# A change to a kernel

A Trainium2 kernel in raw Bass. Each change is traced through the code before it is run; then its result is given, and at the end why.

## The inputs

From the reference program:

~~~python
kernel_name = 'mk_decoder_preln_d1_seqx_r4_3bfc90'
~~~

The reference program's inputs, by name, type and shape:

~~~text
x: float32 [8, 256, 256]
ctx_1024: float32 [8, 256, 256]
L0_attn_in_proj_w: float32 [1160, 256]
L0_attn_conv_w: float32 [640, 4]
L0_attn_conv_b: float32 [640]
L0_attn_dt_bias: float32 [8]
L0_attn_A_log: float32 [8]
L0_attn_D: float32 [8]
L0_attn_ssm_norm_w: float32 [512]
L0_attn_out_proj_w: float32 [256, 512]
L0_attn_rms_w: float32 [256]
L0_attn_fc1_w: float32 [2048, 256]
L0_attn_fc2_w: float32 [256, 1024]
L0_xattn_igate_w: float32 [4, 768]
L0_xattn_igate_b: float32 [4]
L0_xattn_fgate_w: float32 [4, 768]
L0_xattn_fgate_b: float32 [4]
L0_xattn_out_w: float32 [256]
L0_ffn_w_gate: float32 [704, 256]
L0_ffn_w_up: float32 [704, 256]
L0_ffn_w_down: float32 [256, 704]
~~~

## The kernel

This version passes the check below. Parts that the changes do not touch are left out, as marked.

~~~python
from contextlib import ExitStack
import concourse.bass as bass
from concourse import mybir
F32 = mybir.dt.float32
I32 = mybir.dt.int32
BF16 = mybir.dt.bfloat16
ALU = mybir.AluOpType
ACT = mybir.ActivationFunctionType
AX = mybir.AxisListType
P = 128
B, S, D = 8, 256, 256
C = S // P
T = B * C
KD = D // P
DI = 2 * D
NH, HD, NS = 8, 64, 64
CONV = 4
NCH = (DI + 2 * NS) // P
DIN = 2 * DI + 2 * NS + NH
HM = 4 * D
KM = HM // P
XH, XD = 4, 64
FF = 704
KF = -(-FF // P)
GU_ROWS = 2 * FF // P
FFN_W = GU_ROWS * D + KD * FF
QB = 16
LN_EPS = 1e-5
GRID = 1.5 * 2.0 ** 22
SHRINK = 1.0 - 2.0 ** -22
MASKED = -1e30
LEAD = 8
COUNTS = {
# ... lines 34 to 47 left out
def row(buf, i):
    return buf[:, bass.ds(i, 1), :].rearrange("p o c -> p (o c)")
def inner(ap, n):
    return ap.unsqueeze(len(ap.shape)).to_broadcast([*ap.shape, n])
def middle(ap, n):
    return ap.unsqueeze(1).to_broadcast([ap.shape[0], n, ap.shape[1]])
def carry(eng, m):
    eng.sem_inc(m.carried, 1)
def depth_of(stages):
    return max(lag for _, lag in stages)
def step(units, stages, s):
    for stage, lag in stages:
        if 0 <= s - lag < units:
            stage(s - lag, (s - lag) % 2)
# ... lines 62 to 77 left out
def pipelines(eng, units, stages, next_units, next_stages, begin, overlap):
    depth = depth_of(stages) if stages else 0
    if stages:
        for s in range(depth):
            step(units, stages, s)
        steady(eng, units, stages, depth, min(units, begin))
        for s in range(min(units, begin), begin):
            step(units, stages, s)
    for s in range(overlap):
        step(units, stages, begin + s)
        step(next_units, next_stages, s)
    steady(eng, next_units, next_stages, overlap, next_units)
    for s in range(next_units, next_units + overlap):
        step(next_units, next_stages, s)
# ... lines 92 to 107 left out
def build(nc, a, out, stop=None):
    ctx = ExitStack()
    with ctx:
        scope = [ctx]
        def sb(name, shape, dt=F32):
            return scope[-1].enter_context(nc.sbuf_tensor(name, shape, dt))
        def plain(names):
            return {n: ctx.enter_context(nc.semaphore(n)) for n in names.split()}
# ... lines 116 to 119 left out
        ps = ctx.enter_context(nc.psum_tensor("ps", [P, 8, 512], F32))
# ... lines 121 to 164 left out
        def allot_mamba(m):
# ... lines 166 to 172 left out
            m.decay_from_start = sb("decay_from_start", [P, T, NH])
        phase(allot_mamba, (project,), (time_steps,), (scan_and_mlp,), (gates,))
        phase(mixer_and_ffn)
def constants(pool, m, filled, selected):
# ... lines 177 to 186 left out
    def diagonal(t):
        return pool.affine_select(out=t, in_=t, pattern=[[-1, P]], compare_op=ALU.not_equal, fill=1.0,
                                  base=0, channel_multiplier=1)
# ... lines 190 to 200 left out
def project(m):
# ... lines 202 to 210 left out
    PAD = CONV - 1
# ... lines 212 to 219 left out
    ORDER = [4, 0, 1, 2, 3]
    TAPS = [(m.conv_w, "conv_w"), (m.conv_b, "conv_b"), (m.head_c, "head_c")]
    m.LATER = [(m.norm_w, "norm_w"), (m.rms_w, "rms_w"), (m.w_out, "w_out"), (m.w_fc1, "w_fc1"),
               (m.gate_w, "gate_w"), (m.gate_b, "gate_b"), (m.out_w, "out_w")]
    with nc.Block() as block:
        @block.sync
        def _(sp):
            src = m.a["x"].rearrange("(t p) d -> p t d", p=P)
            def load_x(b, p):
                sp.wait_ge(x_in[p], LEAD + 8 * b - 8 * p)
                here = bass.ds(C * b, C)
                sp.dma_start(m.x_res[:, here, :], src[:, here, :]).then_inc(x_in[p], 16)
            pipeline(sp, B, [(load_x, 0)])
            for dst, name in m.LATER:
                sp.dma_start(dst[:], m.a[name]).then_inc(m.later_in, 16)
# ... lines 235 to 287 left out
        def _(pool):
            constants(pool, m, t["filled"], t["selected"])
            def rstds(b, p):
                pool.wait_ge(s["ln_mv"], LEAD + b + 1)
                carry(pool, m)
                pool.tensor_scalar(ve[:, p, :], mv[:, p, :, 1], LN_EPS, None, ALU.add).then_inc(s["ln_ve"], 1)
                pool.wait_ge(s["ln_ve"], LEAD + b + 1)
                pool.tensor_tensor(rstd[:, p, :], ve[:, p, :], m.minus_half[:, 0:C], ALU.pow).then_inc(s["ln_rstd"], 1)
            pipeline(pool, B, [(rstds, 0)])
        @block.tensor
        def _(pe):
            for count in m.to_raise:
                pe.sem_inc(count, LEAD)
            def turn_u(b, p):
                pe.wait_ge(s["u_ready"], LEAD + b + 1)
                pe.wait_ge(s["uT_ready"], LEAD + b)
                for k in range(KD):
                    for c in range(C):
                        last = pe.transpose(bank[0][:, k * S + c * P:k * S + (c + 1) * P],
                                            u_st[:, p, c, k * P:(k + 1) * P], m.ident[:])
                last.then_inc(s["u_read"], 1)
            def channels(b, p):
                pe.wait_ge(t["w_in_in"], 16 * KD)
                pe.wait_ge(s["uT_ready"], LEAD + b + 1)
                for k, ch in enumerate(ORDER):
                    n, r = NCH * b + k, (NCH * p + k) % 2
                    pe.wait_ge(s["xpad_ready"], LEAD + n - 1)
                    w0 = DI + ch * P
                    for kk in range(KD):
                        last = pe.matmul(bank[1 + r][:, 0:S], w_in[:, kk, w0:w0 + P], uT[:, p, kk, :],
                                         start=(kk == 0), stop=(kk == KD - 1))
                    last.then_inc(s["xbc_ps"], 1)
            def rows(b, p):
                pe.wait_ge(s["dt_saved"], LEAD + b)
                for c in range(C):
                    pe.wait_ge(s["z_saved"], LEAD + C * b + c - 1)
                    for kk in range(KD):
                        here, first, final = uT[:, p, kk, c * P:(c + 1) * P], kk == 0, kk == KD - 1
                        last_dt = pe.matmul(bank[7][:, c * NH:(c + 1) * NH], here, w_in[:, kk, DIN - NH:DIN],
                                            start=first, stop=final)
                        last = pe.matmul(bank[3 + c][:], here, w_in[:, kk, 0:DI], start=first, stop=final)
                    last.then_inc(s["z_ps"], 1)
                last_dt.then_inc(s["dt_ps"], 1)
            def score(b, p):
                pe.wait_ge(s["silu_ready"], LEAD + NCH * b + 1)
                pe.wait_ge(s["g_saved"], LEAD + b)
                pe.matmul(bank[6][:, 0:S], bF[:, p, 0:P], cF[:, p, :], start=True, stop=True)
                pe.matmul(bank[6][:, S:S + P], bF[:, p, P:S], cF[:, p, P:S], start=True,
                          stop=True).then_inc(s["g_ps"], 1)
            def turn_x(c):
                def stage(b, p):
                    n = C * b + c
                    pe.wait_ge(s["silu_ready"], LEAD + NCH * b + NCH)
                    pe.wait_ge(s["xs_saved"], LEAD + n)
                    for k in range(DI // P):
                        last = pe.transpose(bank[5][:, k * P:(k + 1) * P], xF[:, p, k, c * P:(c + 1) * P], m.ident[:])
                    last.then_inc(s["xsT_ps"], 1)
                return stage
            pe.wait_ge(t["selected"], 1)
            pipeline(pe, B, [(channels, 2), (score, 3), (rows, 2), (turn_x(0), 3), (turn_u, 1), (turn_x(1), 3)])
        @block.scalar
        def _(act):
# ... lines 350 to 355 left out
            def turned(b, p):
                act.wait_ge(s["u_read"], LEAD + b + 1)
                act.wait_ge(s["z_ps"], LEAD + C * (b - 1))
                act.activation(uT[:, p, :, :].rearrange("p k t -> p (k t)"), bank[0][:], ACT.Copy)\
                   .then_inc(s["uT_ready"], 1)
# ... lines 361 to 364 left out
            def pad(k):
# ... lines 366 to 370 left out
                return stage
            def silu(k):
                def stage(b, p):
                    act.wait_ge(s["conv_ready"], LEAD + NCH * b + k + 1)
                    ch = ORDER[k]
                    if k == 0:
                        act.wait_ge(s["g_ps"], LEAD + b - 1)
                        act.activation(bF[:, p, :], conv[0:NS, p, k, :], ACT.Silu, bias=m.conv_b[0:NS, ch:ch + 1])
                        act.activation(cF[:, p, :], conv[NS:P, p, k, :], ACT.Silu,
                                       bias=m.conv_b[NS:P, ch:ch + 1]).then_inc(s["silu_ready"], 1)
                    else:
                        if k == 1:
                            act.wait_ge(s["xsT_ps"], LEAD + C * (b - 1))
                        act.activation(xF[:, p, ch, :], conv[:, p, k, :], ACT.Silu,
                                       bias=m.conv_b[:, ch:ch + 1]).then_inc(s["silu_ready"], 1)
                return stage
# ... lines 387 to 392 left out
            def save_x(c):
# ... lines 394 to 397 left out
                return stage
            both = [stage for k in range(NCH) for stage in ((pad(k), 2), (silu(k), 3))]
            pipeline(act, B, [*both, (gate(0), 2), (gate(1), 2), (save_x(0), 3), (turned, 1), (save_x(1), 3),
                              (keep, 1)])
def time_steps(m):
    nc, sb, bank = m.nc, m.sb, m.bank
    W = T * NH
    flat = lambda t: t[:].rearrange("p t h -> p (t h)")
    neg_a = sb("neg_a", [P, NH])
    work = [sb(f"sp{k}", [P, W]) for k in range(4)]
    s = m.plain("ts_dve ts_act ts_pe")
    with nc.Block() as block:
        @block.vector
        def _(dve):
            steps = softplus_steps(dve, s["ts_dve"], s["ts_act"], flat(m.dt), flat(m.dt_raw), work, 1.0)
            dve.wait_ge(s["ts_act"], 2)
            dve.tensor_scalar(neg_a[:], neg_a[:], -1.0, None, ALU.mult).then_inc(s["ts_dve"], 1)
            dve.wait_ge(s["ts_dve"], steps + 1)
            dve.tensor_tensor(m.da[:], m.dt[:], middle(neg_a[:], T), ALU.mult).then_inc(s["ts_dve"], 1)
            m.da_at = steps + 2
        @block.tensor
        def _(pe):
            pe.wait_ge(s["ts_dve"], m.da_at)
            pe.matmul(bank[0][:, 0:W], m.gt[:], flat(m.da), start=True, stop=True)
            pe.matmul(bank[1][:, 0:W], m.le[:], flat(m.da), start=True, stop=True).then_inc(s["ts_pe"], 1)
        @block.scalar
        def _(act):
            act.wait_ge(s["ts_dve"], 1)
            act.activation(work[1][:], work[0][:], ACT.Exp, scale=-1.0).then_inc(s["ts_act"], 1)
            act.activation(neg_a[:], m.head_c[:, 1, :], ACT.Exp).then_inc(s["ts_act"], 1)
            act.wait_ge(s["ts_pe"], 1)
            act.activation(flat(m.decay_to_end), bank[0][:, 0:W], ACT.Exp)
            act.activation(flat(m.decay_from_start), bank[1][:, 0:W], ACT.Exp)
def softplus_steps(dve, done, exp_done, out, x, work, sign, before=0):
    absx, e, s2, acc = (w[:] for w in work)
    n = 0
    def step(ins):
        nonlocal n
        n += 1
        ins.then_inc(done, 1)
        dve.wait_ge(done, before + n)
    step(dve.scalar_tensor_tensor(absx, x, -1.0, x, ALU.mult, ALU.max))
    dve.wait_ge(exp_done, 1)
    step(dve.tensor_scalar(s2, e, 2.0, None, ALU.add))
    step(dve.reciprocal(acc, s2))
    step(dve.tensor_tensor(e, e, acc, ALU.mult))
    step(dve.tensor_tensor(s2, e, e, ALU.mult))
    TERMS = 8
    step(dve.tensor_scalar(acc, s2, 1.0 / (2 * TERMS + 1), None, ALU.mult))
    for k in range(TERMS - 1, 0, -1):
        step(dve.scalar_tensor_tensor(acc, acc, 1.0 / (2 * k + 1), s2, ALU.add, ALU.mult))
    step(dve.scalar_tensor_tensor(acc, acc, 1.0, e, ALU.add, ALU.mult))
    step(dve.tensor_scalar(absx, x, sign, 0.0, ALU.mult, ALU.max))
    step(dve.scalar_tensor_tensor(out, acc, 2.0, absx, ALU.mult, ALU.add))
    if sign < 0:
        step(dve.tensor_scalar(out, out, -1.0, None, ALU.mult))
    return n
class Quantiser:
    def __init__(self, dve, done, name, sb, width, lifted=None):
        self.dve, self.done, self.lifted = dve, done, lifted
        self.nb = width // QB
        self.lift = 0.0 if lifted is None else GRID
        self.v = sb(f"{name}_v", [P, width])
        self.g = sb(f"{name}_g", [P, width])
        self.amax = sb(f"{name}_amax", [P, self.nb])
        self.scale = sb(f"{name}_scale", [P, self.nb])
        self.inv = sb(f"{name}_inv", [P, self.nb])
    STEPS = 9
    STEPS_AWAY = 8
    def step(self, k, unit, x):
        dve, done = self.dve, self.done
        away = self.lifted is not None
        blocks = lambda t: t.rearrange("p (n q) -> p n q", q=QB)
        v, g, amax, scale, inv = self.v[:], self.g[:], self.amax[:], self.scale[:], self.inv[:]
        base = LEAD + (self.STEPS_AWAY if away else self.STEPS) * unit
        if away and k == 5:
            return
        if k > 0 and not (away and k == 6):
            dve.wait_ge(done, base + (k if k <= 5 or not away else k - 1))
        if k == 0:
            dve.tensor_reduce(amax, blocks(x), AX.X, ALU.max, apply_absolute_value=True).then_inc(done, 1)
        elif k == 1:
            dve.tensor_scalar(scale, amax, 1.0 / 6.0, 1e-12, ALU.mult, ALU.max).then_inc(done, 1)
        elif k == 2:
            dve.reciprocal(inv, scale).then_inc(done, 1)
        elif k == 3:
            dve.scalar_tensor_tensor(blocks(v), inner(inv, QB), SHRINK, blocks(x), ALU.mult, ALU.mult).then_inc(done, 1)
        elif k == 4:
            dve.tensor_scalar(g.bitcast(I32), v.bitcast(I32), 0x7F800000, None, ALU.bitwise_and).then_inc(done, 1)
        elif k == 5:
            dve.tensor_scalar(g, g, 1.0, GRID, ALU.max, ALU.mult).then_inc(done, 1)
        elif k == 6:
            if away:
                dve.wait_ge(self.lifted, LEAD + unit + 1)
            dve.scalar_tensor_tensor(v, g, self.lift, v, ALU.add, ALU.add).then_inc(done, 1)
        elif k == 7:
            dve.scalar_tensor_tensor(v, g, self.lift, v, ALU.add, ALU.subtract).then_inc(done, 1)
        else:
            dve.scalar_tensor_tensor(blocks(x), blocks(v), -1.0, inner(scale, QB), ALU.mult, ALU.mult).then_inc(done, 1)
def scan_and_mlp(m):
    nc, sb, bank = m.nc, m.sb, m.bank
    ramp = sb("ramp", [P, C, NH, P])
    E = sb("E", [P, 2, C, NH * P])
    dtx = sb("dtx", [P, 2, C, DI])
    edtx = sb("edtx", [P, 2, DI])
    g01 = sb("g01", [P, 2, P])
    dx = sb("dx", [P, C, DI])
    yg = sb("yg", [P, 2, C, DI])
    ygT = sb("ygT", [P, C, DI])
    xn = sb("xn", [P, C, D])
    junk2 = sb("junk2", [P, D], BF16)
    ms = sb("ms", [P, 2, C])
    rs = sb("rs", [P, 2, C])
    ms2 = sb("ms2", [P, 2, C])
    rs2 = sb("rs2", [P, 2, C])
    s = m.counts["scan"]
    t = m.plain("weights_scaled")
    heads = lambda ap: ap.rearrange("p (h c) -> p h c", h=NH)
    over_z = carver(m.zs[:].rearrange("p t e -> p (t e)"))
    over_x = carver(m.xs[:].rearrange("p t e -> p (t e)"))
    PAIRS = KM // 2
    w_fc2 = over_z("w_fc2", [P, KM, D])
    m.ffn_w = over_z("ffn_w", [P, FFN_W])
    gate = over_x("gate", [P, 2, 2 * S])
    hid = over_x("hid", [P, 2, KM, S])
    q = over_x("q", [P, C, D])
    qT = over_x("qT", [P, KD * S])
    kT = over_x("kT", [P, 2, KD, S])
    q_st = sb("q_st", [P, C, 6])
    q_mv = sb("q_mv", [P, C, 2])
    q_ve = sb("q_ve", [P, C])
    q_rstd = sb("q_rstd", [P, C])
    g = m.counts["mlp"]
    l = m.plain("ffn_w_in fc2_in")
    UNIT = FFN_W // B
    wq = Quantiser(nc.vector, g["wq_step"], "wq", over_z, UNIT)
    k_in = (g["k_in0"], g["k_in1"])
    BEGIN, OVERLAP = B + 2, 5
    SCANNED = LEAD + C * B
    with nc.Block() as block:
        @block.sync
        def _(sp):
            sp.wait_ge(s["yg_ready"], SCANNED)
            sp.dma_start(w_fc2, m.a["w_fc2"]).then_inc(l["fc2_in"], 16)
            sp.dma_start(m.ffn_w, m.a["ffn_w"]).then_inc(l["ffn_w_in"], 16)
            def load_k(b, p):
                sp.wait_ge(g["gates_ps"], LEAD + b - 1)
                sp.dma_start(kT[:, p, :, :], m.a["ctxT"][:, :, bass.ds(b * S, S)]).then_inc(k_in[p], 16)
            scan_stages = []
            mlp_stages = [(load_k, 0)]
            pipelines(sp, B, scan_stages, B, mlp_stages, BEGIN, OVERLAP)
        @block.gpsimd
        def _(pool):
            def ramps(b, p):
                for c in range(C):
                    n = C * b + c
                    pool.wait_ge(s["seg_ps"], LEAD + 2 * (n - 1))
                    pool.tensor_tensor(ramp[:, c, :, :], inner(row(m.da, n), P), middle(m.le[:], NH), ALU.mult)\
                        .then_inc(s["ramp_ready"], 1)
                pool.wait_ge(s["y_ps"], LEAD + C * (b - 1))
                pool.tensor_copy(g01[:, p, :], row(m.scores, b)[:, P:2 * P]).then_inc(s["g01_ready"], 1)
            def skips(b, p):
                for c in range(C):
                    n = C * b + c
                    pool.wait_ge(s["y_sum"], LEAD + n - 1)
                    pool.tensor_tensor(heads(dx[:, c, :]), heads(row(m.xs, n)), inner(m.head_c[:, 2, :], HD), ALU.mult)\
                        .then_inc(s["dx_ready"], 1)
            def norm_gate(b, p):
                pool.wait_ge(s["ms_ready"], LEAD + C * (b + 1))
                carry(pool, m)
                pool.tensor_scalar(ms[:, p, :], ms[:, p, :], 1.0 / DI, LN_EPS, ALU.mult, ALU.add).then_inc(s["ms_mean"], 1)
                pool.wait_ge(s["ms_mean"], LEAD + b + 1)
                pool.wait_ge(s["u2_ready"], LEAD + b - 1)
                pool.tensor_tensor(rs[:, p, :], ms[:, p, :], m.minus_half[:, 0:C], ALU.pow).then_inc(s["rs_ready"], 1)
            def norm_sum(b, p):
                pool.wait_ge(s["ms2_ready"], LEAD + C * (b + 1))
                carry(pool, m)
                pool.tensor_scalar(ms2[:, p, :], ms2[:, p, :], 1.0 / D, LN_EPS, ALU.mult, ALU.add)\
                    .then_inc(s["ms2_mean"], 1)
                pool.wait_ge(s["ms2_mean"], LEAD + b + 1)
                pool.tensor_tensor(rs2[:, p, :], ms2[:, p, :], m.minus_half[:, 0:C], ALU.pow).then_inc(s["rs2_ready"], 1)
            def rstds(b, p):
                pool.wait_ge(g["q_mv_ready"], LEAD + b + 1)
                carry(pool, m)
                pool.tensor_scalar(q_ve[:], q_mv[:, :, 1], LN_EPS, None, ALU.add).then_inc(g["q_ve_ready"], 1)
                pool.wait_ge(g["q_ve_ready"], LEAD + b + 1)
                pool.tensor_tensor(q_rstd[:], q_ve[:], m.minus_half[:, 0:C], ALU.pow).then_inc(g["q_rstd_ready"], 1)
            def add_mamba(b, p):
                pool.wait_ge(s["u2_ready"], LEAD + b + 1)
                carry(pool, m)
                here = bass.ds(C * b, C)
                pool.tensor_tensor(m.x_res[:, here, :], m.x_res[:, here, :], m.u_res[:, here, :], ALU.add)\
                    .then_inc(g["x_u"], 1)
            scan_stages = [(ramps, 0), (skips, 1), (norm_gate, 2), (norm_sum, 4)]
            mlp_stages = [(add_mamba, 0), (rstds, 1)]
            pipelines(pool, B, scan_stages, B, mlp_stages, BEGIN, OVERLAP)
        @block.tensor
        def _(pe):
            def decays(b, c):
                n = C * b + c
                pe.wait_ge(s["ramp_ready"], LEAD + n + 1)
                for half in range(2):
                    pe.wait_ge(s["seg_read"], LEAD + 2 * n + half - 1)
                    pe.matmul(bank[half][:], m.gt[:],
                              ramp[:, c, 4 * half:4 * half + 4, :].rearrange("p h t -> p (h t)"),
                              start=True, stop=True).then_inc(s["seg_ps"], 1)
            def turn(b, p, c):
                n = C * b + c
                pe.wait_ge(s["yg_ready"], LEAD + n + 1)
                pe.wait_ge(s["ygT_ready"], LEAD + n)
                for k in range(DI // P):
                    last = pe.transpose(bank[5][:, k * P:(k + 1) * P], yg[:, p, c, k * P:(k + 1) * P], m.ident[:])
                last.then_inc(s["ygT_ps"], 1)
            def project_out(b, c):
                n = C * b + c
                pe.wait_ge(t["weights_scaled"], 1)
                pe.wait_ge(s["ygT_ready"], LEAD + n + 1)
                if c == 0:
                    pe.wait_ge(s["u2_ready"], LEAD + b)
                for k in range(DI // P):
                    last = pe.matmul(bank[6][:, c * D:(c + 1) * D], ygT[:, c, k * P:(k + 1) * P], m.w_out[:, k, :],
                                     start=(k == 0), stop=(k == DI // P - 1))
                last.then_inc(s["o_ps"], 1)
            def mix(b, p, c):
                n = C * b + c
                pe.wait_ge(s["m_ready"], LEAD + n + 1)
                pe.wait_ge(s["dtx_ready"], LEAD + b + 1)
                pe.wait_ge(s["y_sum"], LEAD + n - 1)
                for h in range(NH):
                    last = pe.matmul(bank[2 + c][:, h * HD:(h + 1) * HD], E[:, p, c, h * P:(h + 1) * P],
                                     dtx[:, p, c, h * HD:(h + 1) * HD], start=True, stop=True)
                if c == 1:
                    pe.wait_ge(s["edtx_ready"], LEAD + b + 1)
                    pe.wait_ge(s["g01_ready"], LEAD + b + 1)
                    pe.wait_ge(s["off_ready"], LEAD + b)
                    last = pe.matmul(bank[4][:], g01[:, p, :], edtx[:, p, :], start=True, stop=True)
                last.then_inc(s["y_ps"], 1)
            def turn_xn(b, p):
                pe.wait_ge(s["xn_ready"], LEAD + b + 1)
                pe.wait_ge(s["xnT_ready"], LEAD + b)
                for k in range(KD):
                    for c in range(C):
                        last = pe.transpose(bank[7][:, k * S + c * P:k * S + (c + 1) * P],
                                            xn[:, c, k * P:(k + 1) * P], m.ident[:])
                last.then_inc(s["xnT_ps"], 1)
            def fc1(b, pair):
                n, r = PAIRS * b + pair, pair % 2
                pe.wait_ge(s["xnT_ready"], LEAD + b + 1)
                pe.wait_ge(s["seg_read"], LEAD + 2 * C * B)
                pe.wait_ge(s["y_sum"], LEAD + C * B)
                pe.wait_ge(g["hid_ready"], LEAD + n - 1)
                for half, base in ((0, 0), (2, HM)):
                    for i in range(2):
                        col = base + (2 * pair + i) * P
                        for kk in range(KD):
                            last = pe.matmul(bank[half + r][:, i * S:(i + 1) * S], m.w_fc1[:, kk, col:col + P],
                                             row(m.xnT, b)[:, kk * S:(kk + 1) * S], start=(kk == 0), stop=(kk == KD - 1))
                last.then_inc(g["fc1_ps"], 1)
            def fc2(b, p):
                pe.wait_ge(l["fc2_in"], 16)
                pe.wait_ge(s["off_ready"], LEAD + B)
                pe.wait_ge(s["ygT_ready"], LEAD + C * B)
                pe.wait_ge(g["hid_ready"], LEAD + PAIRS * (b + 1))
                pe.wait_ge(g["x1_ready"], LEAD + C * b)
                for c in range(C):
                    for k in range(KM):
                        last = pe.matmul(bank[4 + c][:, 0:D], hid[:, p, k, c * P:(c + 1) * P], w_fc2[:, k, :],
                                         start=(k == 0), stop=(k == KM - 1))
                    last.then_inc(g["fc2_ps"], 1)
            def turn_q(b, p):
                pe.wait_ge(g["q_ready"], LEAD + b + 1)
                pe.wait_ge(g["qT_kept"], LEAD + b)
                pe.wait_ge(s["u2_ready"], LEAD + B)
                for k in range(KD):
                    for c in range(C):
                        last = pe.transpose(bank[6][:, k * S + c * P:k * S + (c + 1) * P], q[:, c, k * P:(k + 1) * P],
                                            m.ident[:])
                last.then_inc(g["qT_ps"], 1)
            def gates(b, p):
                pe.wait_ge(g["qT_ready"], LEAD + b + 1)
                pe.wait_ge(k_in[p], LEAD + 8 * b + (16 - 8 * p))
                pe.wait_ge(g["gates_saved"], LEAD + b)
                pe.wait_ge(s["xnT_ready"], LEAD + B)
                for c in range(C):
                    for k in range(KD):
                        pe.matmul(bank[7][:, c * 2 * XH:(c + 1) * 2 * XH], qT[:, k * S + c * P:k * S + (c + 1) * P],
                                  m.gate_w[:, k, :], start=(k == 0), stop=False)
                    for k in range(KD):
                        last = pe.matmul(bank[7][:, c * 2 * XH:(c + 1) * 2 * XH], kT[:, p, k, c * P:(c + 1) * P],
                                         m.gate_kv[:, k, :], start=False, stop=(k == KD - 1))
                last.then_inc(g["gates_ps"], 1)
            scan_stages = [ (lambda b, p: turn(b, p, 0), 2), (lambda b, p: decays(b, 0), 0), (lambda b, p: mix(b, p, 0), 1), (lambda b, p: turn(b, p, 1), 2), (lambda b, p: project_out(b, 0), 2), (lambda b, p: decays(b, 1), 0), (lambda b, p: mix(b, p, 1), 1), (lambda b, p: project_out(b, 1), 2), (turn_xn, 5)]
            mlp_stages = [ (lambda b, p: fc1(b, 0), 0), (lambda b, p: fc1(b, 1), 0), (turn_q, 2), (lambda b, p: fc1(b, 2), 0), (lambda b, p: fc1(b, 3), 0), (fc2, 1), (gates, 2)]
            pipelines(pe, B, scan_stages, B, mlp_stages, BEGIN, OVERLAP)
        @block.scalar
        def _(act):
            def decays(b, p, c):
                n = C * b + c
                act.wait_ge(s["y_ps"], LEAD + n - 3)
                for half in range(2):
                    act.wait_ge(s["seg_ps"], LEAD + 2 * n + half + 1)
                    act.activation(E[:, p, c, 512 * half:512 * (half + 1)], bank[half][:], ACT.Exp)\
                       .then_inc(s["seg_read"], 1)
            def squares(b, p, c):
                n = C * b + c
                act.wait_ge(s["yg_ready"], LEAD + n + 1)
                act.wait_ge(s["o_ps"], LEAD + n - 1)
                if c == 0:
                    act.wait_ge(s["rs_ready"], LEAD + b - 1)
                act.activation(ygT[:, c, :], yg[:, p, c, :], ACT.Square, accum_out=ms[:, p, c:c + 1])\
                   .then_inc(s["ms_ready"], 1)
            def turned(b, c):
                n = C * b + c
                act.wait_ge(s["ygT_ps"], LEAD + n + 1)
                act.wait_ge(s["ms_ready"], LEAD + n + 1)
                act.activation(ygT[:, c, :], bank[5][:], ACT.Copy).then_inc(s["ygT_ready"], 1)
            def squares2(b, p):
                act.wait_ge(s["u2_ready"], LEAD + b + 1)
                act.wait_ge(s["rs2_ready"], LEAD + b - 1)
                for c in range(C):
                    n = C * b + c
                    act.wait_ge(s["ms2_ready"], LEAD + n)
                    carry(act, m)
                    act.activation(junk2[:], row(m.u_res, n), ACT.Square,
                                   accum_out=ms2[:, p, c:c + 1]).then_inc(s["ms2_ready"], 1)
            def normed(b, p):
                act.wait_ge(s["rs2_ready"], LEAD + b + 1)
                act.wait_ge(s["xnT_ps"], LEAD + b)
                carry(act, m)
                for c in range(C):
                    last = act.activation(xn[:, c, :], row(m.u_res, C * b + c), ACT.Copy, scale=rs2[:, p, c:c + 1])
                last.then_inc(s["xn_ready"], 1)
            def turned_xn(b, p):
                act.wait_ge(s["xnT_ps"], LEAD + b + 1)
                carry(act, m)
                act.activation(row(m.xnT, b), bank[7][:], ACT.Copy).then_inc(s["xnT_ready"], 1)
            def silu(b, pair):
                n, r = PAIRS * b + pair, pair % 2
                act.wait_ge(s["yg_ready"], SCANNED)
                act.wait_ge(g["fc1_ps"], LEAD + n + 1)
                act.wait_ge(g["hid_ready"], LEAD + n - 1)
                act.activation(gate[:, r, :], bank[2 + r][:], ACT.Silu).then_inc(g["gate_ready"], 1)
            def turned_q(b, p):
                act.wait_ge(g["qT_ps"], LEAD + b + 1)
                act.wait_ge(g["gates_ps"], LEAD + b)
                act.activation(qT[:], bank[6][:], ACT.Copy).then_inc(g["qT_ready"], 1)
                act.activation(row(m.xnT, b), bank[6][:], ACT.Copy).then_inc(g["qT_kept"], 1)
            scan_stages = [ (lambda b, p: squares(b, p, 0), 2), (lambda b, p: turned(b, 0), 2), (lambda b, p: decays(b, p, 0), 0), (lambda b, p: squares(b, p, 1), 2), (lambda b, p: turned(b, 1), 2), (lambda b, p: decays(b, p, 1), 0), (turned_xn, 6), (squares2, 4), (normed, 5)]
            mlp_stages = [ (lambda b, p: silu(b, 0), 0), (lambda b, p: silu(b, 1), 0), (turned_q, 2), (lambda b, p: silu(b, 2), 0), (lambda b, p: silu(b, 3), 0)]
            pipelines(act, B, scan_stages, B, mlp_stages, BEGIN, OVERLAP)
        @block.vector
        def _(dve):
            def inputs(b, p):
                dve.wait_ge(s["y_ps"], LEAD + C * (b - 1))
                for c in range(C):
                    last = dve.tensor_tensor(heads(dtx[:, p, c, :]), heads(row(m.xs, C * b + c)),
                                             inner(row(m.dt, C * b + c), HD), ALU.mult)
                last.then_inc(s["dtx_ready"], 1)
                dve.wait_ge(s["dtx_ready"], LEAD + b + 1)
                dve.tensor_tensor(heads(edtx[:, p, :]), heads(dtx[:, p, 0, :]),
                                  inner(row(m.decay_to_end, C * b), HD), ALU.mult).then_inc(s["edtx_ready"], 1)
            def masks(b, p, c):
                n = C * b + c
                dve.wait_ge(s["seg_read"], LEAD + 2 * (n + 1))
                g = row(m.scores, b)[:, 0:P] if c == 0 else row(m.scores, b)[:, 2 * P:3 * P]
                e = heads(E[:, p, c, :])
                dve.tensor_tensor(e, e, middle(g, NH), ALU.mult).then_inc(s["m_ready"], 1)
            def outputs(b, p, c):
                n = C * b + c
                dve.wait_ge(s["y_ps"], LEAD + n + 1)
                dve.wait_ge(s["dx_ready"], LEAD + n + 1)
                dve.wait_ge(s["ygT_ps"], LEAD + n - 3)
                dve.wait_ge(s["ms_ready"], LEAD + n - 3)
                here, other = yg[:, p, c, :], dx[:, c, :]
                if c == 1:
                    dve.tensor_tensor(heads(here), heads(bank[4][:]), inner(row(m.decay_from_start, n), HD), ALU.mult)\
                       .then_inc(s["off_ready"], 1)
                    dve.wait_ge(s["off_ready"], LEAD + b + 1)
                    dve.tensor_tensor(here, here, other, ALU.add).then_inc(s["y_sum2"], 1)
                    dve.wait_ge(s["y_sum2"], LEAD + b + 1)
                    other = here
                dve.tensor_tensor(here, bank[2 + c][:], other, ALU.add).then_inc(s["y_sum"], 1)
                dve.wait_ge(s["y_sum"], LEAD + n + 1)
                dve.tensor_tensor(yg[:, p, c, :], yg[:, p, c, :], row(m.zs, n), ALU.mult).then_inc(s["yg_ready"], 1)
            def sums(b, p):
                dve.wait_ge(s["rs_ready"], LEAD + b + 1)
                dve.wait_ge(s["o_ps"], LEAD + C * (b + 1))
                for c in range(C):
                    here = row(m.u_res, C * b + c)
                    last = dve.scalar_tensor_tensor(here, bank[6][:, c * D:(c + 1) * D], rs[:, p, c:c + 1], here,
                                                    ALU.mult, ALU.add)
                last.then_inc(s["u2_ready"], 1)
            dve.wait_ge(m.later_in, 16 * len(m.LATER))
            for k in range(DI // P):
                dve.tensor_scalar(m.w_out[:, k, :], m.w_out[:, k, :], m.norm_w[:, k:k + 1], None, ALU.mult)
            for k in range(KD):
                dve.tensor_scalar(m.w_fc1[:, k, :], m.w_fc1[:, k, :], m.rms_w[:, k:k + 1], None, ALU.mult)
            dve.tensor_tensor(m.gate_kv[:], m.gate_w[:, KD:2 * KD, :], m.gate_w[:, 2 * KD:, :], ALU.add)\
               .then_inc(t["weights_scaled"], 1)
            def hidden(b, p, pair):
                n, r = PAIRS * b + pair, pair % 2
                dve.wait_ge(g["gate_ready"], LEAD + n + 1)
                if pair == 0:
                    dve.wait_ge(g["fc2_ps"], LEAD + C * (b - 1))
                dve.tensor_tensor(hid[:, p, 2 * pair:2 * pair + 2, :].rearrange("p k t -> p (k t)"), bank[r][:],
                                  gate[:, r, :], ALU.mult).then_inc(g["hid_ready"], 1)
            def residual(b, p):
                dve.wait_ge(g["x_u"], LEAD + b + 1)
                for c in range(C):
                    n = C * b + c
                    dve.wait_ge(g["fc2_ps"], LEAD + n + 1)
                    dve.tensor_tensor(row(m.x_res, n), row(m.x_res, n), bank[4 + c][:, 0:D], ALU.add)\
                       .then_inc(g["x1_ready"], 1)
                dve.wait_ge(g["x1_ready"], LEAD + C * (b + 1))
                carry(dve, m)
                for c in range(C):
                    last = dve.bn_stats(q_st[:, c, :], row(m.x_res, C * b + c))
                last.then_inc(g["q_stats"], 1)
                dve.wait_ge(g["q_stats"], LEAD + b + 1)
                carry(dve, m)
                for c in range(C):
                    last = dve.bn_aggr(q_mv[:, c, :], q_st[:, c, :])
                last.then_inc(g["q_mv_ready"], 1)
            def gate_rows(b, p):
                dve.wait_ge(g["gates_ps"], LEAD + b + 1)
                dve.tensor_tensor(m.graw[:, bass.ds(C * b, C), :],
                                  bank[7][:, 0:C * 2 * XH].rearrange("p (c g) -> p c g", c=C),
                                  middle(m.gate_b[:], C), ALU.add).then_inc(g["gates_saved"], 1)
            def norm(b, p):
                dve.wait_ge(g["q_rstd_ready"], LEAD + b + 1)
                dve.wait_ge(g["qT_ps"], LEAD + b)
                for c in range(C):
                    last = dve.tensor_scalar(q[:, c, :], row(m.x_res, C * b + c), q_mv[:, c, 0:1], q_rstd[:, c:c + 1],
                                             ALU.subtract, ALU.mult)
                last.then_inc(g["q_ready"], 1)
            def weights(first, end):
                def stage(b, p):
                    if first == 0:
                        dve.wait_ge(l["ffn_w_in"], 16)
                        dve.wait_ge(g["wq_step"], LEAD + Quantiser.STEPS * b)
                    for k in range(first, end):
                        wq.step(k, b, m.ffn_w[:, bass.ds(b * UNIT, UNIT)])
                return stage
            def pair(k):
                return lambda b, p: hidden(b, p, k)
            scan_stages = [ (sums, 3), (inputs, 0), (lambda b, p: outputs(b, p, 0), 1), (lambda b, p: masks(b, p, 0), 0), (lambda b, p: outputs(b, p, 1), 1), (lambda b, p: masks(b, p, 1), 0)]
            mlp_stages = [ (pair(0), 0), (weights(0, 3), 1), (pair(1), 0), (weights(3, 5), 1), (pair(2), 0), (weights(5, 7), 1), (pair(3), 0), (weights(7, 9), 1), (residual, 1), (gate_rows, 2), (norm, 1)]
            pipelines(dve, B, scan_stages, B, mlp_stages, BEGIN, OVERLAP)
def gates(m):
    nc, sb, bank = m.nc, m.sb, m.bank
    ROWS = B * XH
    m.rows_dram = nc.dram_tensor("running_max", (ROWS, 3, S), BF16).ap()
    parts = sb("max_parts", [ROWS, 3, S], BF16)
    rest = sb("max_rest", [ROWS, 2, S])
    ig = sb("ig", [P, C, ROWS])
    fg = sb("fg", [P, C, ROWS])
    lf = sb("lf", [P, C * ROWS])
    work = [sb(f"lsp{k}", [P, C * ROWS]) for k in range(4)]
    igT, lfT, cs, aT, R, nm = (sb(n, [ROWS, S]) for n in ("igT", "lfT", "cs", "aT", "R", "nm"))
    ones = sb("ones", [ROWS, S])
    s = m.plain("gt_dve gt_act gt_pe gt_ones gt_row w_turned w_saved")
    groups = []
    for kk in range(KD):
        for j in range(0, GU_ROWS, 4):
            js = range(j, min(j + 4, GU_ROWS))
            groups.append(([m.ffn_w[:, jj * D + kk * P:jj * D + (kk + 1) * P] for jj in js],
                           m.w_gu[:, kk, j * P:(j + len(js)) * P]))
    for kk in range(KF):
        w = min(P, FF - kk * P)
        at = GU_ROWS * D + kk * P
        groups.append(([m.ffn_w[:, at + i * FF:at + i * FF + w] for i in range(KD)], m.w_dn[0:w, kk, :]))
    BETWEEN = 6
    by_chunk = lambda lo: m.graw[:, :, lo:lo + XH].rearrange("p (b c) h -> p c b h", c=C)
    split = lambda t: t[:].rearrange("p c (b h) -> p c b h", h=XH)
    with nc.Block() as block:
        @block.gpsimd
        def _(pool):
            pool.memset(ones[:], 1.0).then_inc(s["gt_ones"], 1)
        @block.vector
        def _(dve):
            for c in range(C):
                dve.tensor_copy(split(fg)[:, c], by_chunk(XH)[:, c])
                last = dve.tensor_copy(split(ig)[:, c], by_chunk(0)[:, c])
            last.then_inc(s["gt_dve"], 1)
            dve.wait_ge(s["gt_dve"], 1)
            n = 1 + softplus_steps(dve, s["gt_dve"], s["gt_act"], lf[:], fg[:].rearrange("p c r -> p (c r)"), work, -1.0, 1)
            m.lf_at = n
            def step(ins):
                nonlocal n
                n += 1
                ins.then_inc(s["gt_dve"], 1)
                dve.wait_ge(s["gt_dve"], n)
            dve.wait_ge(s["gt_pe"], 1)
            dve.tensor_copy(igT[:], bank[0][0:ROWS, 0:S])
            step(dve.tensor_copy(lfT[:], bank[1][0:ROWS, 0:S]))
            dve.wait_ge(s["gt_ones"], 1)
            step(dve.tensor_tensor_scan(cs[:], ones[:], lfT[:], 0.0, ALU.mult, ALU.add))
            step(dve.scalar_tensor_tensor(aT[:], cs[:], -1.0, lfT[:], ALU.mult, ALU.add))
            step(dve.tensor_tensor(aT[:], aT[:], igT[:], ALU.add))
            step(dve.tensor_tensor_scan(R[:], aT[:], aT[:], -3e38, ALU.max, ALU.max))
            step(dve.tensor_tensor(nm[:], cs[:], R[:], ALU.add))
            m.nm_at = n
            step(dve.tensor_copy(parts[:, 0, :], R[:]))
            step(dve.tensor_tensor(rest[:, 0, :], R[:], parts[:, 0, :], ALU.subtract))
            step(dve.tensor_copy(parts[:, 1, :], rest[:, 0, :]))
            step(dve.tensor_tensor(rest[:, 1, :], rest[:, 0, :], parts[:, 1, :], ALU.subtract))
            step(dve.tensor_copy(parts[:, 2, :], rest[:, 1, :]))
            m.parts_at = n
            dve.tensor_scalar(m.out_w[:], m.out_w[:], 1.0, None, ALU.add)
            dve.wait_ge(s["gt_pe"], 2)
            dve.tensor_copy(m.a_tok[:], bank[2][:, 0:C * ROWS])
            dve.tensor_scalar(m.nm_tok[:], bank[3][:, 0:C * ROWS], 1e-8, None, ALU.add)
        @block.scalar
        def _(act):
            act.wait_ge(s["gt_dve"], 2)
            act.activation(work[1][:], work[0][:], ACT.Exp, scale=-1.0).then_inc(s["gt_act"], 1)
            def save(n):
                dst = groups[n][1]
                act.wait_ge(s["w_turned"], n + 1)
                act.activation(dst, bank[4 + n % 4][0:dst.shape[0], 0:dst.shape[1]], ACT.Copy).then_inc(s["w_saved"], 1)
            for n in range(BETWEEN):
                save(n)
            act.wait_ge(s["gt_dve"], m.nm_at)
            act.activation(nm[:], nm[:], ACT.Exp, scale=-1.0).then_inc(s["gt_act"], 1)
            for n in range(BETWEEN, len(groups)):
                save(n)
        @block.sync
        def _(sp):
            sp.wait_ge(s["gt_dve"], m.parts_at)
            sp.dma_start(m.rows_dram, parts[:]).then_inc(s["gt_row"], 16)
            sp.wait_ge(s["gt_row"], 16)
        @block.tensor
        def _(pe):
            pe.wait_ge(s["gt_dve"], m.lf_at)
            for c in range(C):
                pe.transpose(bank[0][0:ROWS, c * P:(c + 1) * P], ig[:, c, :], m.ident[:])
                last = pe.transpose(bank[1][0:ROWS, c * P:(c + 1) * P], lf[:, c * ROWS:(c + 1) * ROWS], m.ident[:])
            last.then_inc(s["gt_pe"], 1)
            def turn(n):
                if n >= 4:
                    pe.wait_ge(s["w_saved"], n - 3)
                for k, src in enumerate(groups[n][0]):
                    last = pe.transpose(bank[4 + n % 4][0:src.shape[1], k * P:(k + 1) * P], src, m.ident[:])
                last.then_inc(s["w_turned"], 1)
            for n in range(BETWEEN):
                turn(n)
            pe.wait_ge(s["gt_act"], 2)
            for c in range(C):
                pe.transpose(bank[2][:, c * ROWS:(c + 1) * ROWS], aT[:, c * P:(c + 1) * P], m.ident[0:ROWS, 0:ROWS])
                last = pe.transpose(bank[3][:, c * ROWS:(c + 1) * ROWS], nm[:, c * P:(c + 1) * P],
                                    m.ident[0:ROWS, 0:ROWS])
            last.then_inc(s["gt_pe"], 1)
            for n in range(BETWEEN, len(groups)):
                turn(n)
def mixer_and_ffn(m):
    nc, sb, bank, ps = m.nc, m.sb, m.bank, m.ps
    rmax = sb("rmax", [P, 2, XH * S], BF16)
    v = sb("v", [P, 2, C, XH * (XD + 1)])
    kT = sb("kT2", [P, 2, KD, S])
    qT = sb("qT2", [P, 2, KD, S])
    w0 = sb("w0", [P, 2, XH, S])
    w1 = sb("w1", [P, 2, XH, P])
    den = sb("den", [P, 2, C * XH])
    h = sb("h", [P, 2, C * XH, XD])
    sq = sb("sq", [P, C * XH, XD])
    mu = sb("h_mean", [P, C * XH])
    var = sb("var", [P, 2, C * XH])
    rv = sb("rv", [P, 2, C * XH])
    s = m.counts["mlstm"]
    arrived = (s["in0"], s["in1"])
    r_in = (s["r_in0"], s["r_in1"])
    BEGIN, OVERLAP = B - 2, 5
    v_in = (s["v_in0"], s["v_in1"])
    t = m.plain("ones_set")
    def both(ap):
        return ap.rearrange("p (c h) -> p c h", c=C)
    HALF = FF // 2
# ... lines 975 to 988 left out
    with nc.Block() as block:
        @block.sync
        def _(sp):
            def load_r(b, p):
                sp.wait_ge(s["arg1_ps"], LEAD + b - 1)
                carry(sp, m)
                sp.dma_start(rmax[0:3, p, :].rearrange("j (h t) -> j h t", h=XH),
                             m.rows_dram[bass.ds(b * XH, XH), :, :].rearrange("h j t -> j h t")).then_inc(r_in[p], 16)
            def load_qk(b, p):
                sp.wait_ge(s["qk_ps"], LEAD + C * (b - 1))
                carry(sp, m)
                sp.dma_start(kT[:, p, :, :], m.a["ctxT"][:, :, bass.ds(b * S, S)]).then_inc(arrived[p], 16)
                sp.dma_start(qT[:, p, :, :].rearrange("p k t -> p (k t)"), row(m.xnT, b)).then_inc(arrived[p], 16)
            def load_v(b, p):
                sp.wait_ge(s["num_ps"], LEAD + b - 1)
                carry(sp, m)
                for c in range(C):
                    sp.dma_start(v[:, p, c, :].rearrange("p (h e) -> p h e", h=XH)[:, :, 0:XD],
                                 m.a["ctx"][bass.ds((C * b + c) * P, P), :].rearrange("p (h e) -> p h e", h=XH))\
                      .then_inc(v_in[p], 16)
            sp.wait_ge(t["ones_set"], 1)
            def store(t, p):
                sp.wait_ge(f["y_ready"], LEAD + t + 1)
                sp.dma_start(m.out[bass.ds(t, 1), :, :].rearrange("o p d -> (o p) d"), y[:, p, :])\
                  .then_inc(y_out[p], 16)
            mixer = [(load_r, 0), (load_qk, 0), (load_v, 0)]
            forward = [(store, 5)]
            pipelines(sp, B, mixer, T, forward, BEGIN, OVERLAP)
            for each in y_out:
                sp.wait_ge(each, LEAD + 16 * (T // 2))
        @block.tensor
        def _(pe):
# ... lines 1021 to 1102 left out
            forward = [(turn_h, 4), (gate_up, 2), (down, 4), (turn_x, 1)]
            pipelines(pe, B, mixer, T, forward, BEGIN, OVERLAP)
        @block.scalar
        def _(act):
            def exps(b, p):
                for c, (w, src_ps, done) in enumerate(((w0, s["arg0_ps"], s["w0_exp"]), (w1, s["arg1_ps"], s["w1_exp"]))):
                    act.wait_ge(s["num_ps"], LEAD + b - 1)
                    act.wait_ge(src_ps, LEAD + b + 1)
                    carry(act, m)
                    width = S - c * P
                    for i in range(XH):
                        par, k = i // 2, i % 2
                        src = bank[par][:, k * S:(k + 1) * S] if c == 0 else bank[2][:, i * P:(i + 1) * P]
                        at = c * B * XH + 2 * k + par
                        last = act.activation(w[:, p, i, :], src, ACT.Exp,
                                              bias=m.a_tok[:, bass.ds(b * XH + at, 1)])
                    last.then_inc(done, 1)
            def squares(b, p):
                act.wait_ge(s["c_ready"], LEAD + b + 1)
                act.wait_ge(s["v_ready"], LEAD + b)
                act.activation(sq[:].rearrange("p g e -> p (g e)"), h[:, p, :, :].rearrange("p g e -> p (g e)"),
                               ACT.Square).then_inc(s["sq_ready"], 1)
            def turned_h(t, p):
                act.wait_ge(f["hT_ps"], LEAD + t + 1)
                act.wait_ge(f["dn_ps"], LEAD + t - 1)
                flat = hT[:, p, :, :].rearrange("p k t -> p (k t)")
                w = FF - (KF - 1) * P
                act.activation(flat[:, 0:4 * P], bank[5][:], ACT.Copy)
                act.activation(flat[:, 4 * P:5 * P], bank[6][:, 0:P], ACT.Copy)
                act.activation(flat[0:w, 5 * P:6 * P], bank[6][0:w, P:2 * P], ACT.Copy).then_inc(f["hT_ready"], 1)
            def silu(t, p):
                act.wait_ge(f["gu_ps"], LEAD + t + 1)
                act.wait_ge(f["h_prod"], LEAD + t)
                act.activation(sg[:].rearrange("p (j n) -> p j n", j=2), ps[:, 1:3, 0:HALF], ACT.Silu)\
                   .then_inc(f["sg_ready"], 1)
            def turned_x(t, p):
                act.wait_ge(f["xT_ps"], LEAD + t + 1)
                act.wait_ge(f["gu_ps"], LEAD + t - 1)
                act.activation(xT[:, p, :], bank[0][:, 0:KD * P], ACT.Copy).then_inc(f["xT_ready"], 1)
            def lift_h(t, p):
                act.wait_ge(f["hq_step"], LEAD + Quantiser.STEPS_AWAY * t + 5)
                act.activation(hq.g[:], hq.g[:], ACT.Relu, bias=m.grid_bias[:], scale=GRID).then_inc(f["h_lifted"], 1)
            def lift_x(t, p):
                act.wait_ge(f["xq_step"], LEAD + Quantiser.STEPS_AWAY * t + 5)
                act.activation(xq.g[:], xq.g[:], ACT.Relu, bias=m.grid_bias[:], scale=GRID).then_inc(f["x_lifted"], 1)
            mixer = [(exps, 0), (squares, 1)]
            forward = [(turned_h, 4), (lift_h, 3), (lift_x, 1), (silu, 2), (turned_x, 1)]
            pipelines(act, B, mixer, T, forward, BEGIN, OVERLAP)
        @block.vector
        def _(dve):
            def weights(b, p, c):
                n = C * b + c
                w, done = ((w0, s["w0_exp"]), (w1, s["w1_exp"]))[c]
                dve.wait_ge(s["qk_ps"], LEAD + n + 1)
                dve.wait_ge(done, LEAD + b + 1)
                for k in range(2 if c == 0 else 1):
                    mine = (w[:, p, 2 * k:2 * k + 2, :] if c == 0 else w[:, p, :, :]).rearrange("p k t -> p (k t)")
                    last = dve.scalar_tensor_tensor(mine, bank[3 + k if c == 0 else 5][:], XD ** -0.5, mine, ALU.mult,
                                                    ALU.mult)
                last.then_inc(s["w_ready"], 1)
            def normalise(b, p):
# ... lines 1164 to 1167 left out
                STEPS = 5
# ... lines 1169 to 1195 left out
            def tile_stats(t, p):
# ... lines 1197 to 1201 left out
                dve.bn_aggr(mv[:, p, :], st[:, p, :]).then_inc(f["f_mv_ready"], 1)
            def norm(t, p):
                dve.wait_ge(f["f_rstd_ready"], LEAD + t + 1)
                dve.wait_ge(f["xT_ps"], LEAD + t - 1)
# ... lines 1206 to 1231 left out
            last = [stage for k in range(6, 9) for stage in ((step_h(k), 3), (step_x(k), 1))]
            mixer = [(lambda b, p: weights(b, p, 0), 0), (variance, 2), (normalise, 1), (lambda b, p: weights(b, p, 1), 0), (scale, 2)]
            forward = [(product, 3), (norm, 1), *first, (output, 5), (tile_stats, 0), *last]
            pipelines(dve, B, mixer, T, forward, BEGIN, OVERLAP)
        @block.gpsimd
        def _(pool):
            def rstds(b, p):
                pool.wait_ge(s["v_ready"], LEAD + b + 1)
                pool.wait_ge(s["hn_ready"], LEAD + b - 1)
                carry(pool, m)
                pool.tensor_scalar(var[:, p, :], var[:, p, :], 1.0 / XD, LN_EPS, ALU.mult, ALU.add).then_inc(s["v_mean"], 1)
                pool.wait_ge(s["v_mean"], LEAD + b + 1)
                pool.tensor_tensor(rv[:, p, :], var[:, p, :], m.minus_half[:, 0:C * XH], ALU.pow).then_inc(s["v_rstd"], 1)
            def residual(b, p):
                pool.wait_ge(s["hn_ready"], LEAD + b + 1)
                rows = h[:, p, :, :].rearrange("p (c h) e -> p c (h e)", c=C)
                pool.tensor_tensor(rows, rows, middle(m.out_w[:], C), ALU.mult).then_inc(s["hn_scaled"], 1)
                pool.wait_ge(s["hn_scaled"], LEAD + b + 1)
                here = m.x_res[:, bass.ds(C * b, C), :]
                pool.tensor_tensor(here, here, rows, ALU.add).then_inc(s["x2_ready"], C)
            pool.memset(rmax[:], 0.0)
            pool.memset(v[:], 1.0).then_inc(t["ones_set"], 1)
            def tile_rstd(t, p):
                pool.wait_ge(f["f_mv_ready"], LEAD + t + 1)
                carry(pool, m)
                pool.tensor_scalar(ve[:, p, :], mv[:, p, 1:2], LN_EPS, None, ALU.add).then_inc(f["f_ve_ready"], 1)
                pool.wait_ge(f["f_ve_ready"], LEAD + t + 1)
                pool.tensor_tensor(rstd[:, p, :], ve[:, p, :], m.minus_half[:, 0:1], ALU.pow).then_inc(f["f_rstd_ready"], 1)
            mixer = [(rstds, 2), (residual, 2)]
            forward = [(tile_rstd, 0)]
            pipelines(pool, B, mixer, T, forward, BEGIN, OVERLAP)
def kernel(**inputs):
    import numpy as np
# ... lines 1265 to 1273 left out
    def tiles(v):
        return v.reshape(-1, P, *v.shape[1:]).swapaxes(0, 1)
    def spread(v):
        return np.broadcast_to(v, (P, *v.shape))
# ... lines 1278 to 1299 left out
    aps = {k[3:]: nc.dram_tensor(k, v.shape, mybir.dt.from_np(v.dtype), kind="ExternalInput").ap()
           for k, v in arrays.items()}
    out = nc.dram_tensor("out", (T, P, D), F32, kind="ExternalOutput").ap()
# ... lines 1303 to 1305 left out
STOP = None
~~~

## The check

Each version is built for the chip and then run in the instruction-level simulator with its race detector on. The run must end, and the outputs must be finite and agree with the reference within bounds. A version can fail by a data race, a semaphore race, a deadlock, NaN or inf, wrong values, a read of memory that it has not written, or a refusal by the build. The simulator fills memory that was never written with NaN and refuses most reads of bytes that still belong to an earlier tile.

## Change 1, to the kernel above

~~~diff
--- before.py
+++ after.py
@@ -532,7 +532,7 @@
     UNIT = FFN_W // B
     wq = Quantiser(nc.vector, g["wq_step"], "wq", over_z, UNIT)
     k_in = (g["k_in0"], g["k_in1"])
-    BEGIN, OVERLAP = B + 2, 5
+    BEGIN, OVERLAP = B + 1, 5
     SCANNED = LEAD + C * B
     with nc.Block() as block:
         @block.sync
@@ -687,7 +687,9 @@
                                          m.gate_kv[:, k, :], start=False, stop=(k == KD - 1))
                 last.then_inc(g["gates_ps"], 1)
             scan_stages = [ (lambda b, p: turn(b, p, 0), 2), (lambda b, p: decays(b, 0), 0), (lambda b, p: mix(b, p, 0), 1), (lambda b, p: turn(b, p, 1), 2), (lambda b, p: project_out(b, 0), 2), (lambda b, p: decays(b, 1), 0), (lambda b, p: mix(b, p, 1), 1), (lambda b, p: project_out(b, 1), 2), (turn_xn, 5)]
-            mlp_stages = [ (lambda b, p: fc1(b, 0), 0), (lambda b, p: fc1(b, 1), 0), (turn_q, 2), (lambda b, p: fc1(b, 2), 0), (lambda b, p: fc1(b, 3), 0), (fc2, 1), (gates, 2)]
+            mlp_stages = [
+                (lambda b, p: fc1(b, 0), 0), (gates, 3), (lambda b, p: fc1(b, 1), 0), (lambda b, p: fc1(b, 2), 0),
+                (lambda b, p: fc1(b, 3), 0), (fc2, 1), (turn_q, 2)]
             pipelines(pe, B, scan_stages, B, mlp_stages, BEGIN, OVERLAP)
         @block.scalar
         def _(act):
@@ -841,7 +843,7 @@
             def pair(k):
                 return lambda b, p: hidden(b, p, k)
             scan_stages = [ (sums, 3), (inputs, 0), (lambda b, p: outputs(b, p, 0), 1), (lambda b, p: masks(b, p, 0), 0), (lambda b, p: outputs(b, p, 1), 1), (lambda b, p: masks(b, p, 1), 0)]
-            mlp_stages = [ (pair(0), 0), (weights(0, 3), 1), (pair(1), 0), (weights(3, 5), 1), (pair(2), 0), (weights(5, 7), 1), (pair(3), 0), (weights(7, 9), 1), (residual, 1), (gate_rows, 2), (norm, 1)]
+            mlp_stages = [ (pair(0), 0), (weights(0, 3), 1), (pair(1), 0), (weights(3, 5), 1), (pair(2), 0), (weights(5, 7), 1), (pair(3), 0), (weights(7, 9), 1), (residual, 1), (gate_rows, 3), (norm, 1)]
             pipelines(dve, B, scan_stages, B, mlp_stages, BEGIN, OVERLAP)
 def gates(m):
     nc, sb, bank = m.nc, m.sb, m.bank
~~~

### Trace

1. Hunks in order.
- Hunk 1: `BEGIN, OVERLAP = B + 1, 5`. BEGIN goes from 10 to 9 on all five engines of `scan_and_mlp`.
- Hunk 2: PE `mlp_stages`. `gates` goes from lag 2, last, to lag 3, second. `turn_q` goes from third to last, lag 2. Touches banks 6 and 7, `qT_ps`, `gates_ps`, `xnT_ready`.
- Hunk 3: DVE `gate_rows` goes from lag 2 to lag 3. Touches bank 7, `graw`, `gates_saved`.

2. Does the scan still drain? `pipelines` runs scan steps to BEGIN + OVERLAP - 1 = 13. The largest scan lag is 6 (`turned_xn`), so its last unit, b=7, runs at step 13. PE `turn_xn`(7) runs at step 12. Every unit is issued. The MLP tail reaches step 8 + 5 - 1 = 12, and lag 3 needs only 10. No stage is dropped. The bodies of `steady` and `pipeline` are left out, but the overlap is plain Python: `step(units, stages, begin + s)` and then `step(next_units, next_stages, s)`.

3. Overlap table with BEGIN = 9: s=0 is scan 9, s=1 is scan 10, s=2 is scan 11, s=3 is scan 12, s=4 is scan 13. On ACT, `turned_xn`(6) and `normed`(7) run in s=3, and `turned_xn`(7) in s=4. Before the change scan 13 fell in s=3.

4. Early bank use: does fc1 at s=0 meet scan users of banks 0-3? `fc1` waits `s["seg_read"], LEAD + 2 * C * B` and `s["y_sum"], LEAD + C * B`. DVE `outputs`(7) is at scan step 8, before its s=0, and `decays`(7) is at step 7. Both waits can be met and they order the banks. `fc2` waits `off_ready` LEAD + 8 and `ygT_ready` LEAD + 16 for banks 4 and 5; `turned`(7) is ACT scan step 9. Closed.

5. `turn_q` moved last: does s=2 stall? ACT order there is silu(2,0), silu(2,1), turned_q(0), silu(2,2), silu(2,3). `turned_q`(0) needs `qT_ps` LEAD + 1, now behind fc1(2,3). fc1(2,3) has n=11 and waits `hid_ready` LEAD + 10, that is hidden units n=0..9, the last being hidden(2,1). That needs only silu(2,1), which is ahead of turned_q(0). fc2(1) waits `hid_ready` LEAD + 8 and `x1_ready` LEAD + 2, supplied by residual(0) in DVE s=1. `turn_q`(0) waits `q_ready` LEAD + 1 from norm(0), also DVE s=1, and `u2_ready` LEAD + 8 from sums(7), scan step 10. So s=2 completes.

6. s=3 on PE: scan 12 gives `turn_xn`(7), needing `xn_ready` LEAD + 8 and `xnT_ready` LEAD + 7. ACT scan 12 supplies both: turned_xn(6), then normed(7), whose `rs2_ready` LEAD + 8 comes from Pool norm_sum(7) at scan 11. Then fc1(3,0), n=12, waits `hid_ready` LEAD + 11, met by hidden(2,2). It raises `fc1_ps` to LEAD + 13.

7. Next on PE is gates(0). `qT_ready` LEAD + 1 is met from s=2. It also has `pe.wait_ge(s["xnT_ready"], LEAD + B)`, needing all eight `turned_xn`. Can ACT reach turned_xn(7)? That is in s=4, after all of ACT's s=3 MLP stages. ACT passes silu(3,0) with `fc1_ps` LEAD + 13, then reaches silu(3,1), n=13, waiting `g["fc1_ps"], LEAD + n + 1` = LEAD + 14. The fourteenth increment is fc1(3,1), issued by PE after gates(0). ACT also has turned_q(1) there, needing `qT_ps` LEAD + 2 from turn_q(1) and `gates_ps` LEAD + 1, both at or behind gates(0) on PE.

8. Does another increment open this? The only printed increment of `xnT_ready` is in `turned_xn`; `turned_q` writes xnT but raises `qT_kept`. PE waits sit in its instruction stream, and the Trainium skill's tensor engine page limits PE reordering to pulling weight loads ahead, with matmuls in program order. ACT is strict FIFO there. So the cycle is PE gates(0) → ACT turned_xn(7) → ACT silu(3,1) → PE fc1(3,1) → PE gates(0).

9. Cross-check against the earlier version: gates(0) was last in s=2, after all fc1(2,·) and turn_q(0), so ACT could finish s=2 and reach scan 13 at the start of s=3. No cycle there; the new one comes from the shifted BEGIN together with gates placed before fc1(b,1).

10. `gate_rows` at lag 3: DVE waits `gates_ps` LEAD + 1 in s=3, paired with gates(0). It would be consistent, but is starved by the same cycle.

11. Weighing: no race or illegal operand was found before s=3, and the wait cycle holds on every schedule. The forecast is a deadlock, PE in gates(0) and ACT in silu(3,1).

Verdict before the run: it deadlocks (chance of passing: 2 in 100).

### Result

The version deadlocked.

~~~text
DeadlockException: Deadlock detected!
simulate(): machine quiescent with 46 timeline(s) still parked — deadlock:
  core 0 I-1780: parked on SemWait { wait: SyncWait { sync_type: semaphore, id: 170, ant_name: Some("gates_ps"), wait_mode: sem_ge_imm, wait_value: Some(9), wait_reg: None }, receive_overhead_ns: 0 }
  core 0 I-2088: parked on SemWait { wait: SyncWait { sync_type: semaphore, id: 163, ant_name: Some("q_mv_ready"), wait_mode: sem_ge_imm, wait_value: Some(11), wait_reg: None }, receive_overhead_ns: 8 }
  core 0 I-2890: parked on SemWait { wait: SyncWait { sync_type: semaphore, id: 151, ant_name: Some("xnT_ready"), wait_mode: sem_ge_imm, wait_value: Some(16), wait_reg: None }, receive_overhead_ns: 29 }
  core 0 I-3768: parked on SemWait { wait: SyncWait { sync_type: semaphore, id: 157, ant_name: Some("fc1_ps"), wait_mode: sem_ge_imm, wait_value: Some(22), wait_reg: None }, receive_overhead_ns: 4 }
[cut]
~~~

## Trying a fix

Steps 7 and 8 found it: `xnT_ready` 16 is `gates`(0) needing all eight `turned_xn`, and `fc1_ps` 22 is `silu`(3, 1). The repair must issue `turned_xn`(7) before ACT's s=3 MLP stages; lag 5, behind `normed`, does so and keeps every changed line.

~~~diff
--- before.py
+++ after.py
@@ -745,5 +745,5 @@
                 act.activation(qT[:], bank[6][:], ACT.Copy).then_inc(g["qT_ready"], 1)
                 act.activation(row(m.xnT, b), bank[6][:], ACT.Copy).then_inc(g["qT_kept"], 1)
-            scan_stages = [ (lambda b, p: squares(b, p, 0), 2), (lambda b, p: turned(b, 0), 2), (lambda b, p: decays(b, p, 0), 0), (lambda b, p: squares(b, p, 1), 2), (lambda b, p: turned(b, 1), 2), (lambda b, p: decays(b, p, 1), 0), (turned_xn, 6), (squares2, 4), (normed, 5)]
+            scan_stages = [ (lambda b, p: squares(b, p, 0), 2), (lambda b, p: turned(b, 0), 2), (lambda b, p: decays(b, p, 0), 0), (lambda b, p: squares(b, p, 1), 2), (lambda b, p: turned(b, 1), 2), (lambda b, p: decays(b, p, 1), 0), (squares2, 4), (normed, 5), (turned_xn, 5)]
             mlp_stages = [ (lambda b, p: silu(b, 0), 0), (lambda b, p: silu(b, 1), 0), (turned_q, 2), (lambda b, p: silu(b, 2), 0), (lambda b, p: silu(b, 3), 0)]
             pipelines(act, B, scan_stages, B, mlp_stages, BEGIN, OVERLAP)
~~~

At scan step 12 ACT runs `normed`(7), PE runs `turn_xn`(7), and ACT then runs `turned_xn`(7) before its MLP stages, so `gates`(0) can start. PE's earlier stages of a step need only ACT stages that still precede `turned_xn`, so no new cycle appears. All waits on bank 7 and `xn` stay. ACT's scan depth falls from 6 to 5, which PE already uses; the left-out body of `steady` is a small risk, as is a hidden race. Chance of passing: 88 in 100.

The patched version passed the check.

The run confirms that `turned_xn` at lag 5 cures the wait cycle with all the change's lines kept; the patched version was not run on a chip. It adds no wait, but gives up one step of slack: ACT now ends a scan step on the same step's `turn_xn`. `BEGIN = B + 2` is another place, where scan step 13 would open ACT's trip 3 (not run). No run tested `BEGIN` or the lag 3 hunks alone.

## Why change 1 failed

The rule comes from the code: a wait cannot be met by an increment issued behind its own dependents. Before the change, `BEGIN = B + 2` put ACT's last scan step at the head of trip 3, and `gates`(0) stood last in PE's trip 2, so nothing that ACT needed first lay behind it. A chip would hang too: the Trainium skill's tensor engine page gives ScalarE a strict FIFO and keeps matmuls in program order.

The trace in hindsight. The forecast of a deadlock was right. Steps 7 and 8 decided it and hold: the result shows both waits that they name. The recount of steps 2, 5 and 6 agrees. Step 2 noted that `steady` and `pipeline` are left out; the failing trips run in the printed overlap loop, so the verdict does not rest on the details of those bodies. The patched version passed with `BEGIN` and the place of `gates` unchanged, so neither is wrong by itself; the fault was `BEGIN = B + 1` meeting `turned_xn` at lag 6. Step 9 also names the place of `gates` before fc1(b,1). That place is part of the cycle that was met, but the printed code gives a cycle without it. With `gates` last in trip 3, `turned_q`(1) would still wait on ACT for `gates_ps` LEAD + 1, ahead of `turned_xn`(7). With `gates` at its old place, last in trip 2, `silu`(3,0) would wait for fc1(3,0), which PE issues behind `gates`(0). Neither variant was run.

To carry over. When the overlap start of two software pipelines is moved, place each engine's last scan step in its new trip, and check that every wait for all B units is met by a stage issued before anything that depends on the waiting stage.
